# A change to a kernel

A Trainium2 kernel in raw Bass for eight cores. Each change is traced through the code before it is run; then its result is given, and at the end why.

## The inputs

From the reference program:

~~~python
kernel_name = 'mk_cond_resid_d2_seqx_r8_51d876'
~~~

The reference program's inputs, by name, type and shape, before any split over the cores:

~~~text
x: float32 [8, 128, 256]
cond_2048: float32 [8, 256]
L0_cond_Wq: float32 [128, 128]
L0_cond_Wo: float32 [128, 128]
L1_cond_ada_w: float32 [256, 1536]
L1_cond_ada_b: float32 [1536]
L1_cond_qkv_w: float32 [256, 6144]
L1_cond_qkv_b: float32 [6144]
L1_cond_out_w: float32 [2048, 256]
L1_cond_out_b: float32 [256]
L1_cond_ffn_w1: float32 [256, 1024]
L1_cond_ffn_b1: float32 [1024]
L1_cond_ffn_w2: float32 [1024, 256]
L1_cond_ffn_b2: float32 [256]
~~~

## The kernel

This version passes the check below. Parts that the changes do not touch are left out, as marked.

~~~python
from contextlib import ExitStack
import concourse.bass as bass
from concourse import mybir
F32 = mybir.dt.float32
F32R = mybir.dt.float32r
ALU = mybir.AluOpType
ACT = mybir.ActivationFunctionType
AX = mybir.AxisListType
P = 128
CORES = 8
T = 256
D = 128
NH0, DK = 8, 16
NH1, DH = 16, 128
DIM, INNER, MLP = T, NH1 * DH, 4 * T
KT = DIM // P
NEG = 1e30
LN_EPS = 1e-6
HEAD_ROWS = 32
MASK_ROW = DK
MAX_ROW = DK + 1
TILES = 2
TILE_HEADS = NH0 // TILES
HALF_SCALE1 = float(DH) ** -0.25
PAIRS = NH1 // 2
HPG = 4
GROUPS = NH1 // HPG
MB = MLP // P
AT = 4
V_STEPS = (0, 3, 5)
SPLIT_MB = MB - 2
FIRST_BUSY, LN_BUSY = 6, (4, 3)
X_IN, W_REP, ROLES = 0, T, T + TILES * P
FRONT = ROLES + 3
MASK, TEMB, ADA_B, QKV_B, B1 = 0, T, T + 2, T + 14, T + 62
TABLE = T + 70
GATE_ROWS, OUT_B_ROW, B2_ROW = 0, 2 * DIM, 3 * DIM
def row_roles():
    import numpy as np
    t = np.zeros((P, 3), np.float32)
    for j in range(TILE_HEADS):
        o = j * HEAD_ROWS
        t[o:o + DK, 0] = DK ** -0.5
        t[o + MASK_ROW] = NEG, -NEG, 1.0
        t[o + MAX_ROW, 1] = 1.0
    return t
def build_program(nc, front, table, rows, wo_t, ada_w, w_qk, w_v, w_out, w_1, w_2, out):
    ctx = ExitStack()
    with ctx:
        def sb(name, shape, dt=F32):
            return ctx.enter_context(nc.sbuf_tensor(name, shape, dt))
        semaphores = {}
        def s(name):
            if name not in semaphores:
                semaphores[name] = ctx.enter_context(nc.semaphore("s_" + name))
            return semaphores[name]
        head = sb("head", [P, FRONT])
        x_in = head[:, X_IN:X_IN + T]
        w_rep = head[:, W_REP:ROLES].rearrange("p (g n) -> p g n", g=TILES)
        w_q = head[:, W_REP:ROLES].rearrange("p (h r) -> p h r", r=HEAD_ROWS)[:, :, 0:DK]
        role = head[:, ROLES:ROLES + 3]
        tab = sb("tab", [P, TABLE])
        mask_bc = tab[:, MASK:MASK + T]
        rows_bc = sb("rows_bc", [P, 4 * DIM])
        temb = tab[:, TEMB:TEMB + KT]
        qkv_b = tab[:, QKV_B:QKV_B + 3 * NH1]
        ident = sb("ident", [P, P])
        ada = sb("ada", [P, 3, KT, 2 * DIM])
        temb_wide = sb("temb_wide", [P, KT, P])
        mod = sb("mod", [P, 8])
        mod_b = sb("mod_b", [P, 8])
        gate_bc = sb("gate_bc", [P, 2, DIM])
        gate_bias = sb("gate_bias", [P, 2, DIM])
        epsilon = sb("epsilon", [P, 1])
        stats = sb("stats", [P, 2, 6])
        moments = sb("moments", [P, 2, 2])
        deviation = sb("deviation", [P, 2])
        rstd = sb("rstd", [P, 2])
        w_o = sb("w_o", [P, 2, 2, P])
        ones_c = sb("ones_c", [P, 2, 32])
        ones = nc.const_aps.tensor(1.0, [P, P], F32)
# ... lines 82 to 88 left out
        xm = sb("xm", [P, DIM])
# ... lines 90 to 111 left out
        at = sb("at", [P, AT, 2, D])
        x_gate = sb("x_gate", [P, DIM])
        x_base = sb("x_base", [P, DIM])
        hidden = sb("hidden", [P, MB, D])
        hidden_h = sb("hidden_h", [P, MB, D], F32R)
        hidden_l = sb("hidden_l", [P, MB, D], F32R)
        banks = [ctx.enter_context(nc.psum_tensor(f"bank{i}", [P, 512], F32)) for i in range(8)]
        bank_z, bank_values, bank_warm = banks[4:6], banks[6], banks[7]
        bank_sums, bank_context, bank_out0 = (banks[0], banks[4]), (banks[1], banks[5]), banks[6]
        bank_gates, bank_mod = banks[2], (banks[5], banks[0])
        bank_x1 = banks[4:6]
        bank_qk = banks[0:2]
        bank_v = banks[2]
        bank_s = banks[3:5]
        bank_t, bank_o = (banks[5], banks[0]), banks[7]
        bank_a = [banks[6]] * (PAIRS - 2) + [banks[1], banks[2]]
        bank_x2 = banks[3:5]
        bank_h = [banks[i] for i in (0, 1, 2, 5)]
        bank_f = banks[6]
        def three(pe, dst, ah, al, bh, bl, start, stop):
            pe.matmul(dst, al, bh, start=start, stop=False)
            pe.matmul(dst, ah, bl, start=False, stop=False)
            return pe.matmul(dst, ah, bh, start=False, stop=stop)
        def ln_moments(dve, l, src, ready, count):
            dve.wait_ge(ready, count)
            dve.bn_stats(stats[:, l, :], src).then_inc(s(f"ln_sums{l}"), 1)
            dve.wait_ge(s(f"ln_sums{l}"), 1)
            dve.bn_aggr(moments[:, l, :], stats[:, l, :]).then_inc(s(f"ln_moments{l}"), 1)
        def ln_deviation(act, l):
            if l == 0:
                act.wait_ge(s("epsilon"), 1)
            act.wait_ge(s(f"ln_moments{l}"), 1)
            act.activation(deviation[:, l:l + 1], moments[:, l, 1:2], ACT.Sqrt, bias=epsilon[:, :]).then_inc(s(f"ln_deviation{l}"), 1)
        def ln_normal(dve, l, src):
            dve.wait_ge(s(f"ln_deviation{l}"), 1)
            dve.reciprocal(rstd[:, l:l + 1], deviation[:, l:l + 1]).then_inc(s(f"ln_rstd{l}"), 1)
            dve.wait_ge(s(f"ln_rstd{l}"), 1)
            dve.tensor_scalar(xn[:, :], src, moments[:, l, 0:1], rstd[:, l:l + 1],
                              ALU.subtract, ALU.mult).then_inc(s(f"ln_normal{l}"), 1)
        def ln_turn(pe, l, bank):
            pe.wait_ge(s(f"ln_normal{l}"), 1)
            for k in range(KT):
                pe.transpose(bank[k][:, 0:P], xn[:, k * P:(k + 1) * P], ident[:, :]).then_inc(s(f"ln_turned{l}"), 1)
        def ln_modulate_act(act, l, bank, dst):
            act.wait_ge(s("modulation"), l + 1)
            act.wait_ge(s(f"ln_turned{l}"), 1)
            act.activation(dst[:, 0, :], bank[0][:, 0:P], ACT.Identity, bias=mod[:, 4 * l:4 * l + 1],
                           scale=mod[:, 4 * l + 2:4 * l + 3]).then_inc(s(f"ln_modulated{l}"), 1)
        def ln_modulate_dve(dve, l, bank, dst):
            dve.wait_ge(s("modulation"), l + 1)
            dve.wait_ge(s(f"ln_turned{l}"), 2)
            dve.tensor_scalar(dst[:, 1, :], bank[1][:, 0:P], mod[:, 4 * l + 3:4 * l + 4], mod[:, 4 * l + 1:4 * l + 2],
                              ALU.mult, ALU.add).then_inc(s(f"ln_modulated{l}"), 1)
        blk = ctx.enter_context(nc.Block())
        @blk.sync
        def _(sp):
            def load_ada(part):
                sp.dma_start(ada[:, part, :, :].rearrange("p k n -> p (k n)"), ada_w[part]).then_inc(s(f"ld_ada{part}"), 16)
            def load_qk(p):
                sp.dma_start(wqk[:, p, :, :, :].rearrange("p k w n -> p (k w n)"), w_qk[p])\
                  .then_inc(s(f"ld_qk{p}"), 16)
            def load_chunk(what, g):
                dst = (wv if what == "v" else wo)[:, g, :, :].rearrange("p a n -> p (a n)")
                sp.dma_start(dst, (w_v if what == "v" else w_out)[g]).then_inc(s(f"ld_{what}{g}"), 16)
            sp.dma_start(head[:, :], front).then_inc(s("ld_front"), 16)
            sp.dma_start(tab[:, :], table).then_inc(s("ld_table"), 16)
            sp.wait_ge(s("ld_front"), 16)
            load_ada(0)
            sp.dma_start(w_o[:, :, :, :], wo_t).then_inc(s("ld_w_o"), 16)
            load_qk(0)
            load_ada(1)
            load_qk(1)
            load_chunk("v", 0)
            sp.dma_start(rows_bc[:, :], rows.partition_broadcast(P)).then_inc(s("ld_rows"), 16)
            load_chunk("o", 0)
            load_qk(2)
            load_chunk("v", 1)
            load_qk(3)
            load_chunk("o", 1)
            load_qk(4)
            load_chunk("v", 2)
            load_ada(2)
            sp.wait_ge(s("weighed"), 2)
            sp.wait_ge(s("qk_biased"), 2)
            sp.dma_start(w2.rearrange("p m n -> p (m n)"), w_2).then_inc(s("ld_w2"), 16)
            sp.wait_ge(s("qk_biased"), 3)
            load_qk(5)
            load_chunk("o", 2)
            sp.wait_ge(s("qk_biased"), 4)
            load_qk(6)
            load_chunk("v", 3)
            sp.wait_ge(s("qk_biased"), 5)
            load_qk(7)
            load_chunk("o", 3)
            sp.wait_ge(s("qk_biased"), 6)
            sp.dma_start(w1.rearrange("p k n -> p (k n)"), w_1).then_inc(s("ld_w1"), 16)
            sp.wait_ge(s("result"), 1)
            sp.dma_start(out, result[:, :]).then_inc(s("stored"), 16)
            sp.wait_ge(s("stored"), 16)
        @blk.gpsimd
        def _(pool):
            pool.memset(ident[:, :], 0.0).then_inc(s("zeroed"), 1)
            pool.memset(ones_c[:, :, :], 0.0).then_inc(s("zeroed"), 1)
            pool.wait_ge(s("zeroed"), 2)
            pool.affine_select(out=ident[:, :], in_=ident[:, :], compare_op=ALU.not_equal, fill=1.0, base=0,
                               pattern=[[-1, P]], channel_multiplier=1).then_inc(s("constants"), 1)
            for a in range(2):
                pool.memset(ones_c[:, a, 16 * a:16 * a + 16], 1.0).then_inc(s("constants"), 1)
            pool.memset(max_cols[:, :, :, :], 0.0).then_inc(s("max_columns_zeroed"), 1)
            pool.memset(v_cols[:, :, :, :, :], 0.0).then_inc(s("value_columns_zeroed"), 1)
            pool.memset(epsilon[:, :], LN_EPS).then_inc(s("epsilon"), 1)
            pool.wait_ge(s("ld_table"), 16)
            for l in range(2):
                last = pool.tensor_scalar(mod_b[:, 4 * l:4 * l + 4], tab[:, ADA_B + 6 * l:ADA_B + 6 * l + 4], 1.0, 0.0,
                                          ALU.mult, ALU.add)
            last.then_inc(s("mod_b_copied"), 1)
            pool.wait_ge(s("mod_b_copied"), 1)
            scales = mod_b[:, :].rearrange("p (l i) -> p l i", l=2)[:, :, 2:4]
            pool.tensor_scalar(scales, scales, 1.0, None, ALU.add).then_inc(s("mod_b"), 1)
            pool.tensor_scalar(qk_b[:, :].rearrange("p (h w) -> p w h", w=2),
                               qkv_b[:, 0:2 * NH1].rearrange("p (w h) -> p w h", w=2), HALF_SCALE1, None, ALU.mult)                .then_inc(s("qk_bias"), 1)
            pool.wait_ge(s("ln_modulated0"), KT)
            pool.wait_ge(s("gates_read"), 1)
            pool.wait_ge(s("ld_rows"), 16)
            pool.tensor_tensor(gate_bc[:, :, :].rearrange("p g n -> p (g n)"), gate_bc[:, :, :].rearrange("p g n -> p (g n)"),
                               rows_bc[:, GATE_ROWS:GATE_ROWS + 2 * DIM], ALU.add).then_inc(s("gates"), 1)
            pool.wait_ge(s("gates"), 1)
            for g in range(GROUPS):
                pool.wait_ge(s(f"ld_o{g}"), 16)
                pool.tensor_tensor(wo[:, g, :, :], wo[:, g, :, :],
                                   gate_bc[:, 0, :].unsqueeze(1).to_broadcast([P, HPG, DIM]), ALU.mult)\
                    .then_inc(s("weights_gated"), 1)
            for i in range(SPLIT_MB // 2):
                two = slice(2 * i, 2 * i + 2)
                pool.wait_ge(s("w2_gated"), i + 1)
                pool.tensor_scalar(w2_h[:, two, :], w2[:, two, :], 1.0, 0.0, ALU.mult, ALU.add).then_inc(s("w2_high"), 1)
                pool.wait_ge(s("w2_high"), i + 1)
                pool.tensor_tensor(w2_l[:, two, :], w2[:, two, :], w2_h[:, two, :].bitcast(F32), ALU.subtract)\
                    .then_inc(s("w2_split"), 1)
            pool.wait_ge(s("ln_modulated1"), KT)
            pool.wait_ge(s("x_base"), 1)
            pool.tensor_tensor(x_base[:, :], x_base[:, :], x2[:, :], ALU.add).then_inc(s("x_base"), 1)
        @blk.tensor
        def _(pe):
            def keep_busy(n, bank):
                for _ in range(n):
                    pe.matmul(bank[:, 0:P], ones, ones, start=True, stop=True)
            def queries(g):
                if g == 0:
                    pe.wait_ge(s("ld_front"), 16)
                pe.matmul(bank_z[g][:, 0:T], w_rep[:, g, :], x_in[:, :], start=True, stop=True).then_inc(s("queries"), 1)
            def values():
                for k in range(2):
                    mm = pe.matmul(bank_values[:, k * P:(k + 1) * P], x_in[:, k * P:(k + 1) * P], w_q,
                                   start=True, stop=True)
                mm.then_inc(s("values"), 1)
            def scores_qk(g):
                pe.wait_ge(s("right"), g + 1)
                for k in range(2):
                    for j in range(TILE_HEADS):
                        o = HEAD_ROWS * j
                        if g == 1 and k == 0 and j == 2:
                            pe.wait_ge(s("value_columns"), 1)
                        mm = pe.matmul(banks[TILE_HEADS * g + j][:, k * T:(k + 1) * T],
                                       left[o:o + MAX_ROW, g, k * P:(k + 1) * P], right[o:o + MAX_ROW, g, :],
                                       start=True, stop=True)
                        if k == 1:
                            mm.then_inc(s("scores_q"), 1)
            def max_rows(g):
                pe.wait_ge(s("row_max"), TILE_HEADS * (g + 1))
                if g == 0:
                    pe.wait_ge(s("constants"), 3)
                for k in range(2):
                    mm = pe.transpose(banks[TILE_HEADS * g][:, k * P:(k + 1) * P], max_cols[:, g, k, :], ident[:, :])
                mm.then_inc(s("max_rows"), 1)
            def scores_kq(g):
                pe.wait_ge(s("left_with_max"), g + 1)
                if g == 1:
                    pe.wait_ge(s("modulation"), 1)
                for k in range(2):
                    for j in range(TILE_HEADS):
                        o = HEAD_ROWS * j
                        mm = pe.matmul(banks[TILE_HEADS * g + j][:, k * T:(k + 1) * T],
                                       right[o:o + MAX_ROW + 1, g, k * P:(k + 1) * P],
                                       left_max[o:o + MAX_ROW + 1, g, :], start=True, stop=True)
                        if k == 1:
                            mm.then_inc(s("scores_k"), 1)
            def modulation(l, columns):
                for i in columns:
                    for k in range(KT):
                        mm = pe.matmul(bank_mod[l][:, i:i + 1], ada[:, 2 * l, k, i * P:(i + 1) * P], temb[:, k:k + 1],
                                       start=(k == 0), stop=(k == KT - 1))
                mm.then_inc(s("modulation_products"), 1)
            def gates(k):
                if k == 0:
                    pe.wait_ge(s("temb_wide"), 1)
                    pe.wait_ge(s("ld_ada1"), 16)
                pe.matmul(bank_gates[:, :], temb_wide[:, k, :], ada[:, 1, k, :],
                          start=(k == 0), stop=(k == KT - 1)).then_inc(s("gate_products"), 1)
            def weigh(bank, a, k, columns):
                for half in range(2):
                    for j in range(4):
                        h = 4 * a + j
                        mm = pe.matmul(bank[32 * j:32 * j + 32, 0:P], columns(k, h, half),
                                       exp0[:, h, k, half * P:(half + 1) * P],
                                       start=(k == 0 and half == 0), stop=(k == 1 and half == 1))
                return mm
            def sums(a):
                pe.wait_ge(s("exps"), TILE_HEADS * (a + 1))
                for k in range(2):
                    mm = weigh(bank_sums[a], a, k, lambda k, h, half: ones_c[:, half, :])
                mm.then_inc(s("summed"), 1)
            def context(a):
                for k in range(2):
                    mm = weigh(bank_context[a], a, k, lambda k, h, half: v_cols[:, k, h, half, :])
                mm.then_inc(s("weighed"), 1)
            def add_input():
                pe.wait_ge(s("exps"), NH0 - 1)
                pe.matmul(bank_out0[:, 0:T], ident[:, :], x_in[:, :], start=True, stop=False)
            def project(a):
                pe.wait_ge(s("normalised"), a + 1)
                if a == 0:
                    pe.wait_ge(s("ld_w_o"), 16)
                for half in range(2):
                    mm = pe.matmul(bank_out0[:, half * P:(half + 1) * P], w_o[:, a, half, :], context0[:, a, :],
                                   start=False, stop=(a == 1 and half == 1))
                mm.then_inc(s("projected"), 1)
            def busy_after(h, bank):
                pe.wait_ge(s("row_max"), h)
                keep_busy(2, bank)
# ... lines 342 to 347 left out
            scores_qk(1)
            for h in range(TILE_HEADS - 1):
                busy_after(h + 1, banks[h])
            max_rows(0)
            keep_busy(2, banks[1])
            scores_kq(0)
            busy_after(TILE_HEADS + 2, banks[TILE_HEADS + 1])
            pe.wait_ge(s("ld_ada0"), 16)
            modulation(0, (0, 1))
            max_rows(1)
            modulation(0, (2, 3))
            scores_kq(1)
            sums(0)
            context(0)
            add_input()
            sums(1)
            context(1)
            project(0)
            project(1)
            for k in range(KT):
                gates(k)
            keep_busy(1, bank_warm)
            ln_turn(pe, 0, bank_x1)
            keep_busy(2, bank_warm)
            def project_qk(p):
                pe.wait_ge(s(f"ld_qk{p}"), 16)
                if p >= 2:
                    pe.wait_ge(s("qk_biased"), p - 1)
                for w in range(4):
                    for k in range(KT):
                        mm = pe.matmul(bank_qk[p % 2][:, w * D:(w + 1) * D], wqk[:, p, k, w, :], x1[:, k, :],
                                       start=(k == 0), stop=(k == KT - 1))
                mm.then_inc(s("qk_products"), 1)
            def project_v(g):
                pe.wait_ge(s(f"ld_v{g}"), 16)
                if g:
                    pe.wait_ge(s("v_read"), g)
                else:
                    pe.wait_ge(s("gates_read"), 1)
                for k in range(KT):
                    mm = pe.matmul(bank_v[:, :], x1[:, k, :], wv[:, g, k, :], start=(k == 0), stop=(k == KT - 1))
                mm.then_inc(s("v_products"), 1)
            def scores(p):
                if p >= 2:
                    pe.wait_ge(s("exps1"), p - 1)
                pe.wait_ge(s("qk_biased"), p + 1)
                for a in range(2):
                    mm = pe.matmul(bank_s[p % 2][:, a * D:(a + 1) * D], qk[:, p % 2, 2 * a, :], qk[:, p % 2, 2 * a + 1, :],
                                   start=True, stop=True)
                mm.then_inc(s("scores"), 1)
            def turn(p):
                pe.wait_ge(s("probs"), p + 1)
                if 1 <= p < PAIRS - 1:
                    pe.wait_ge(s("probs_t"), p)
                for a in range(2):
                    mm = pe.transpose(bank_t[p // (PAIRS - 1)][:, a * D:(a + 1) * D], prob[:, p % 2, a, :], ident[:, :])
                mm.then_inc(s("probs_turned"), 1)
            def attend(p):
                pe.wait_ge(s("probs_t"), p + 1)
                pe.wait_ge(s("v_read"), p // 2 + 1)
                if p == 0:
                    pe.wait_ge(s("layer0_kept"), 1)
                if 0 < p < PAIRS - 2:
                    pe.wait_ge(s("attention"), p)
                for a in range(2):
                    j = 2 * (p % 2) + a
                    mm = pe.matmul(bank_a[p][:, a * D:(a + 1) * D], v_sb[:, (p // 2) % 2, j * DH:(j + 1) * DH],
                                   prob_t[:, p % 2, a * D:(a + 1) * D], start=True, stop=True)
                mm.then_inc(s("attended"), 1)
            def out_project(p):
                pe.wait_ge(s("attention"), p + 1)
                if p % 2 == 0:
                    pe.wait_ge(s("weights_gated"), p // 2 + 1)
                for a in range(2):
                    mm = pe.matmul(bank_o[:, 0:DIM], at[:, p % AT, a, :], wo[:, p // 2, 2 * (p % 2) + a, :],
                                   start=(p == 0 and a == 0), stop=(p == PAIRS - 1 and a == 1))
                mm.then_inc(s("out_products"), 1)
            pe.wait_ge(s("ln_modulated0"), KT)
            project_qk(0)
            project_qk(1)
            project_v(0)
            scores(0)
            scores(1)
            for p in range(PAIRS - 2):
                project_qk(p + 2)
                turn(p)
                if p in V_STEPS:
                    project_v(1 + V_STEPS.index(p))
# ... lines 436 to 442 left out
            out_project(PAIRS - 4)
            turn(PAIRS - 1)
            out_project(PAIRS - 3)
            attend(PAIRS - 1)
            out_project(PAIRS - 2)
            out_project(PAIRS - 1)
            pe.wait_ge(s("ld_ada2"), 16)
            modulation(1, range(4))
            keep_busy(LN_BUSY[0], bank_h[1])
            ln_turn(pe, 1, bank_x2)
            keep_busy(LN_BUSY[1], bank_h[1])
            def ffn_in(m):
                if m == 0:
                    pe.wait_ge(s("ln_modulated1"), KT)
                    pe.wait_ge(s("ld_w1"), 16)
                if m >= len(bank_h):
                    pe.wait_ge(s("hidden"), m - len(bank_h) + 1)
                for k in range(KT):
                    mm = pe.matmul(bank_h[m % len(bank_h)][:, 0:D], w1[:, k, m * P:(m + 1) * P], x2_t[:, k, :],
                                   start=(k == 0), stop=(k == KT - 1))
                mm.then_inc(s("hidden_products"), 1)
# ... lines 464 to 483 left out
        def _(act):
# ... lines 485 to 489 left out
            def exponentials(h):
                act.wait_ge(s("scores_k"), h + 1)
                act.activation(exp0[:, h, :, :].rearrange("p k t -> p (k t)"), banks[h][:, :], ACT.Exp)\
                   .then_inc(s("exps"), 1)
            def value_columns():
                act.wait_ge(s("values"), 1)
                act.wait_ge(s("value_columns_zeroed"), 1)
                v = bank_values[:, 0:2 * P].rearrange("p (k h e) -> p k h e", k=2, h=NH0)
                for half in range(2):
                    for k in range(2):
                        last = act.activation(v_cols[:, k, :, half, 16 * half:16 * half + 16], v[:, k, :, :], ACT.Copy)
                last.then_inc(s("value_columns"), 1)
            value_columns()
            for h in range(NH0):
                exponentials(h)
            act.activation(warm[:, 2:3], ones[:, 0:1], ACT.Sqrt)
            ln_deviation(act, 0)
            ln_modulate_act(act, 0, bank_x1, x1)
            act.activation(warm[:, 0:1], ones[:, 0:1], ACT.Exp)
            act.wait_ge(s("gate_products"), KT)
            act.activation(gate_bc[:, :, :].rearrange("p g n -> p (g n)"), bank_gates[:, :], ACT.Copy)\
               .then_inc(s("gates_read"), 1)
            act.activation(xm[:, :], bank_out0[:, 0:T], ACT.Copy).then_inc(s("layer0_kept"), 1)
            def softmax_exp(p):
                act.wait_ge(s("row_max1"), p + 1)
                if p >= 2:
                    act.wait_ge(s("probs_turned"), p - 1)
                    act.wait_ge(s("inverse_sums1"), p - 1)
                for a in range(2):
                    last = act.activation(prob[:, p % 2, a, :], bank_s[p % 2][:, a * D:(a + 1) * D], ACT.Exp,
                                          bias=nmax1[:, p % 2, a:a + 1], scale=1.0, accum_out=sum1[:, p % 2, a:a + 1])
                last.then_inc(s("exps1"), 1)
            def values_out(g):
                act.wait_ge(s("v_products"), g + 1)
                if g >= 2:
                    act.wait_ge(s("attended"), 2 * (g - 1))
                act.activation(v_sb[:, g % 2, :], bank_v[:, :], ACT.Copy).then_inc(s("v_read"), 1)
            def probs_out(p):
                act.wait_ge(s("probs_turned"), p + 1)
                if p >= 2:
                    act.wait_ge(s("attended"), p - 1)
                act.activation(prob_t[:, p % 2, :], bank_t[p // (PAIRS - 1)][:, 0:2 * D], ACT.Copy).then_inc(s("probs_t"), 1)
            values_out(0)
            softmax_exp(0)
# ... lines 534 to 537 left out
                    values_out(1 + V_STEPS.index(p))
                if p == PAIRS - 3:
                    probs_out(PAIRS - 2)
                softmax_exp(p + 2)
            probs_out(PAIRS - 1)
            act.activation(warm[:, 3:4], ones[:, 0:1], ACT.Sqrt)
            ln_deviation(act, 1)
            act.activation(warm[:, 1:2], nmax1[:, 0, 0:1], ACT.Gelu)
            ln_modulate_act(act, 1, bank_x2, x2_t)
            for m in range(MB):
                act.wait_ge(s("hidden_products"), m + 1)
                act.activation(hidden[:, m, :], bank_h[m % len(bank_h)][:, 0:D], ACT.Gelu,
                               bias=tab[:, B1 + m:B1 + m + 1], scale=1.0).then_inc(s("hidden"), 1)
        @blk.vector
        def _(dve):
            def left_operand(g):
                dve.wait_ge(s("queries"), g + 1)
                dve.scalar_tensor_tensor(left[:, g, :], bank_z[g][:, 0:T], role[:, 2:3], mask_bc[:, :], ALU.add, ALU.mult)\
                   .then_inc(s("left"), 1)
            def row_max(h):
                g, j = divmod(h, TILE_HEADS)
                if h == 0:
                    dve.wait_ge(s("max_columns_zeroed"), 1)
                dve.wait_ge(s("scores_q"), h + 1)
                dve.tensor_reduce(max_cols[:, g, :, HEAD_ROWS * j + MAX_ROW],
                                  banks[h][:, :].rearrange("p (k t) -> p k t", k=2), AX.X, ALU.max, negate=True)\
                   .then_inc(s("row_max"), 1)
            def left_with_max(g):
                dve.wait_ge(s("max_rows"), g + 1)
                dve.tensor_tensor(left_max[:, g, :], banks[TILE_HEADS * g][:, 0:T], left[:, g, :], ALU.add)\
                   .then_inc(s("left_with_max"), 1)
            def divide(a):
                dve.wait_ge(s("summed"), a + 1)
                dve.reciprocal(inv_sum0[:, a, :], bank_sums[a][:, 0:P]).then_inc(s("inverse_sums"), 1)
                dve.wait_ge(s("inverse_sums"), a + 1)
                dve.wait_ge(s("weighed"), a + 1)
                dve.tensor_tensor(context0[:, a, :], bank_context[a][:, 0:P], inv_sum0[:, a, :], ALU.mult)\
                   .then_inc(s("normalised"), 1)
            def modulation(l):
                dve.wait_ge(s("modulation_products"), 2 + l)
                if l == 0:
                    dve.wait_ge(s("mod_b"), 1)
                dve.tensor_tensor(mod[:, 4 * l:4 * l + 4], bank_mod[l][:, 0:4], mod_b[:, 4 * l:4 * l + 4], ALU.add)\
                   .then_inc(s("modulation"), 1)
            dve.wait_ge(s("ld_table"), 16)
            for g in range(TILES):
                left_operand(g)
            for h in range(TILE_HEADS + 1):
                row_max(h)
            left_with_max(0)
            for h in range(TILE_HEADS + 1, NH0):
                row_max(h)
            left_with_max(1)
            modulation(0)
            dve.tensor_copy(temb_wide[:, :, :], temb[:, :].unsqueeze(2).to_broadcast([P, KT, P])).then_inc(s("temb_wide"), 1)
            divide(0)
            divide(1)
            ln_moments(dve, 0, bank_out0[:, 0:T], s("projected"), 2)
            ln_normal(dve, 0, bank_out0[:, 0:T])
            ln_modulate_dve(dve, 0, bank_x1, x1)
            def qk_biased(p):
                dve.wait_ge(s("qk_products"), p + 1)
                if p >= 2:
                    dve.wait_ge(s("scores"), p - 1)
                if p == 0:
                    dve.wait_ge(s("qk_bias"), 1)
                dve.scalar_tensor_tensor(qk[:, p % 2, :, :], bank_qk[p % 2][:, :].rearrange("p (w n) -> p w n", w=4), HALF_SCALE1,
                                         qk_b[:, 4 * p:4 * p + 4].unsqueeze(2).to_broadcast([P, 4, D]), ALU.mult, ALU.add)                   .then_inc(s("qk_biased"), 1)
            def softmax_max(p):
                dve.wait_ge(s("scores"), p + 1)
                if p >= 2:
                    dve.wait_ge(s("exps1"), p - 1)
                dve.tensor_reduce(nmax1[:, p % 2, :], bank_s[p % 2][:, 0:2 * D].rearrange("p (a t) -> p a t", a=2),
                                  AX.X, ALU.max, negate=True).then_inc(s("row_max1"), 1)
            def softmax_divide(p):
                dve.wait_ge(s("exps1"), p + 1)
                dve.reciprocal(inv1[:, p % 2, :], sum1[:, p % 2, :]).then_inc(s("inverse_sums1"), 1)
                dve.wait_ge(s("inverse_sums1"), p + 1)
                dve.tensor_tensor(prob[:, p % 2, :, :], prob[:, p % 2, :, :],
                                  inv1[:, p % 2, :].unsqueeze(2).to_broadcast([P, 2, D]), ALU.mult)\
                   .then_inc(s("probs"), 1)
            def attention_biased(p):
                dve.wait_ge(s("attended"), p + 1)
                if p >= AT:
                    dve.wait_ge(s("out_products"), p - AT + 1)
                dve.tensor_tensor(at[:, p % AT, :, :], bank_a[p][:, 0:2 * D].rearrange("p (a n) -> p a n", a=2),
                                  qkv_b[:, 2 * NH1 + 2 * p:2 * NH1 + 2 * p + 2].unsqueeze(2).to_broadcast([P, 2, D]),
                                  ALU.add).then_inc(s("attention"), 1)
            for p in range(2):
                qk_biased(p)
            softmax_max(0)
            softmax_divide(0)
            softmax_max(1)
            qk_biased(2)
            softmax_divide(1)
            def gate_biases():
                dve.wait_ge(s("gates"), 1)
                dve.tensor_tensor(gate_bias[:, :, :], gate_bc[:, :, :],
                                  rows_bc[:, OUT_B_ROW:].rearrange("p (g n) -> p g n", g=2), ALU.mult)\
                   .then_inc(s("gate_bias"), 1)
            def gate_w2(i):
                if i == 0:
                    dve.wait_ge(s("ld_w2"), 16)
                two = slice(2 * i, 2 * i + 2)
                dve.tensor_tensor(w2[:, two, :], w2[:, two, :], gate_bc[:, 1, :].unsqueeze(1).to_broadcast([P, 2, DIM]),
                                  ALU.mult).then_inc(s("w2_gated"), 1)
            def residuals():
                dve.wait_ge(s("gate_bias"), 1)
                dve.wait_ge(s("layer0_kept"), 1)
                dve.tensor_tensor(x_gate[:, :], xm[:, :], gate_bias[:, 0, :], ALU.add).then_inc(s("x_gate"), 1)
                dve.tensor_tensor(x_base[:, :], xm[:, :], gate_bias[:, 1, :], ALU.add).then_inc(s("x_base"), 1)
            for p in range(PAIRS - 2):
                if p:
                    qk_biased(p + 2)
                if p == 0:
                    gate_biases()
                elif p <= MB // 2:
                    gate_w2(p - 1)
                else:
                    residuals()
                softmax_max(p + 2)
                attention_biased(p)
                softmax_divide(p + 2)
            attention_biased(PAIRS - 2)
            attention_biased(PAIRS - 1)
            dve.wait_ge(s("out_products"), PAIRS)
            dve.wait_ge(s("x_gate"), 1)
            dve.tensor_tensor(x2[:, :], bank_o[:, 0:DIM], x_gate[:, :], ALU.add).then_inc(s("attention_out"), 1)
            ln_moments(dve, 1, x2[:, :], s("attention_out"), 1)
            ln_normal(dve, 1, x2[:, :])
            modulation(1)
            ln_modulate_dve(dve, 1, bank_x2, x2_t)
            for m in range(SPLIT_MB):
                dve.wait_ge(s("hidden"), m + 1)
                dve.tensor_copy(hidden_h[:, m, :], hidden[:, m, :]).then_inc(s("hidden_high"), 1)
                dve.wait_ge(s("hidden_high"), m + 1)
                dve.tensor_tensor(hidden_l[:, m, :], hidden[:, m, :], hidden_h[:, m, :].bitcast(F32), ALU.subtract)\
                   .then_inc(s("hidden_low"), 1)
            dve.wait_ge(s("ffn_products"), 1)
            dve.wait_ge(s("x_base"), 2)
            dve.tensor_tensor(result[:, :], bank_f[:, 0:DIM], x_base[:, :], ALU.add).then_inc(s("result"), 1)
def lay_out(inputs):
    import numpy as np
    c = np.ascontiguousarray
    i = {k: np.asarray(v) for k, v in inputs.items()}
    wq_t = i["L0_cond_Wq"].T
    rep = np.zeros((P, NH0, HEAD_ROWS), np.float32)
    rep[:, :, 0:DK] = wq_t.reshape(P, NH0, DK)
    wo_t = np.zeros((4, 2, DK, 2, 2, D), np.float32)
    for half in range(2):
        wo_t[:, half, :, :, half, :] = i["L0_cond_Wo"].T.reshape(2, 4, DK, D).transpose(1, 2, 0, 3)
    ada_w = i["L1_cond_ada_w"].reshape(KT, P, 6, DIM)[:, :, [0, 1, 2, 5, 3, 4]].reshape(KT, P, 3, 2 * DIM).transpose(2, 1, 0, 3)
    ada_w = ada_w.reshape(3, P, KT * 2 * DIM)
    qkv = i["L1_cond_qkv_w"].reshape(KT, P, 3, NH1, DH)
    w_qk = qkv[:, :, 0:2].reshape(KT, P, 2, PAIRS, 2, DH).transpose(3, 1, 0, 4, 2, 5).reshape(PAIRS, P, KT * 4 * DH)
    w_v = qkv[:, :, 2].reshape(KT, P, GROUPS, HPG * DH).transpose(2, 1, 0, 3).reshape(GROUPS, P, KT * HPG * DH)
    w_out = i["L1_cond_out_w"].reshape(GROUPS, HPG, DH, DIM).transpose(0, 2, 1, 3).reshape(GROUPS, P, HPG * DIM)
    shared = {
        "wo_t": wo_t.reshape(P, 2, 2, D),
        "ada_w": c(ada_w),
        "w_qk": c(w_qk), "w_v": c(w_v), "w_out": c(w_out),
        "w_1": c(i["L1_cond_ffn_w1"].reshape(KT, P, MLP).transpose(1, 0, 2).reshape(P, KT * MLP)),
        "w_2": c(i["L1_cond_ffn_w2"].reshape(MB, P, DIM).transpose(1, 0, 2).reshape(P, MB * DIM)),
        "rows": np.concatenate([i["L1_cond_ada_b"][2 * DIM:3 * DIM], i["L1_cond_ada_b"][5 * DIM:6 * DIM],
                                i["L1_cond_out_b"], i["L1_cond_ffn_b2"]]),
    }
    cores = []
    for b in range(CORES):
        front = np.concatenate([i["x"][b], rep.reshape(P, TILES * P), row_roles()], axis=1)
        table = np.concatenate([
            np.broadcast_to(i["cond_2048"][b], (P, T)), i["cond_2048"][b].reshape(KT, P).T,
            i["L1_cond_ada_b"].reshape(12, P).T, i["L1_cond_qkv_b"].reshape(3 * NH1, DH).T,
            i["L1_cond_ffn_b1"].reshape(MB, P).T], axis=1)
        cores.append({"front": c(front), "table": c(table), **shared})
    return cores
def kernel(**inputs):
# ... lines 714 to 718 left out
    aps = {n: nc.dram_tensor(n + "_dram", a.shape, mybir.dt.from_np(a.dtype), kind="ExternalInput").ap()
           for n, a in cores[0].items()}
    aps["out"] = nc.dram_tensor("out_dram", (D, DIM), F32, kind="ExternalOutput").ap()
# ... lines 722 to 726 left out
~~~

## The check

Each version is built for the chip and then run in the instruction-level simulator with its race detector on. The run must end, and the outputs must be finite and agree with the reference within bounds. A version can fail by a data race, a semaphore race, a deadlock, NaN or inf, wrong values, a read of memory that it has not written, or a refusal by the build. The simulator fills memory that was never written with NaN and refuses most reads of bytes that still belong to an earlier tile.

## Change 1, to the kernel above

~~~diff
--- before.py
+++ after.py
@@ -22,6 +22,8 @@
 TILES = 2
 TILE_HEADS = NH0 // TILES
 HALF_SCALE1 = float(DH) ** -0.25
+ROW = 32
+ROWS = P // ROW
 PAIRS = NH1 // 2
 HPG = 4
 GROUPS = NH1 // HPG
@@ -34,7 +36,6 @@
 FRONT = ROLES + 3
 MASK, TEMB, ADA_B, QKV_B, B1 = 0, T, T + 2, T + 14, T + 62
 TABLE = T + 70
-GATE_ROWS, OUT_B_ROW, B2_ROW = 0, 2 * DIM, 3 * DIM
 def row_roles():
     import numpy as np
     t = np.zeros((P, 3), np.float32)
@@ -61,16 +62,17 @@
         role = head[:, ROLES:ROLES + 3]
         tab = sb("tab", [P, TABLE])
         mask_bc = tab[:, MASK:MASK + T]
-        rows_bc = sb("rows_bc", [P, 4 * DIM])
+        row_b = sb("row_b", [P, 2, P])
         temb = tab[:, TEMB:TEMB + KT]
         qkv_b = tab[:, QKV_B:QKV_B + 3 * NH1]
         ident = sb("ident", [P, P])
         ada = sb("ada", [P, 3, KT, 2 * DIM])
-        temb_wide = sb("temb_wide", [P, KT, P])
+        temb_wide = sb("temb_wide", [P, KT, ROW])
+        mod_rows = sb("mod_rows", [P, 2, P])
+        gate_rows = sb("gate_rows", [P, 2, P])
         mod = sb("mod", [P, 8])
         mod_b = sb("mod_b", [P, 8])
         gate_bc = sb("gate_bc", [P, 2, DIM])
-        gate_bias = sb("gate_bias", [P, 2, DIM])
         epsilon = sb("epsilon", [P, 1])
         stats = sb("stats", [P, 2, 6])
         moments = sb("moments", [P, 2, 2])
@@ -118,7 +120,7 @@
         banks = [ctx.enter_context(nc.psum_tensor(f"bank{i}", [P, 512], F32)) for i in range(8)]
         bank_z, bank_values, bank_warm = banks[4:6], banks[6], banks[7]
         bank_sums, bank_context, bank_out0 = (banks[0], banks[4]), (banks[1], banks[5]), banks[6]
-        bank_gates, bank_mod = banks[2], (banks[5], banks[0])
+        bank_rows, bank_mod, bank_gates = (banks[0], banks[3], banks[0]), (banks[1], banks[5]), banks[7]
         bank_x1 = banks[4:6]
         bank_qk = banks[0:2]
         bank_v = banks[2]
@@ -182,7 +184,7 @@
             load_ada(1)
             load_qk(1)
             load_chunk("v", 0)
-            sp.dma_start(rows_bc[:, :], rows.partition_broadcast(P)).then_inc(s("ld_rows"), 16)
+            sp.dma_start(row_b[:, :, :].rearrange("p a n -> p (a n)"), rows).then_inc(s("ld_rows"), 16)
             load_chunk("o", 0)
             load_qk(2)
             load_chunk("v", 1)
@@ -228,13 +230,13 @@
             pool.wait_ge(s("mod_b_copied"), 1)
             scales = mod_b[:, :].rearrange("p (l i) -> p l i", l=2)[:, :, 2:4]
             pool.tensor_scalar(scales, scales, 1.0, None, ALU.add).then_inc(s("mod_b"), 1)
+            pool.tensor_scalar(temb_wide[:, :, :], temb[:, :].unsqueeze(2).to_broadcast([P, KT, ROW]), 1.0, None, ALU.mult)\
+                .then_inc(s("temb_wide"), 1)
             pool.tensor_scalar(qk_b[:, :].rearrange("p (h w) -> p w h", w=2),
                                qkv_b[:, 0:2 * NH1].rearrange("p (w h) -> p w h", w=2), HALF_SCALE1, None, ALU.mult)                .then_inc(s("qk_bias"), 1)
             pool.wait_ge(s("ln_modulated0"), KT)
-            pool.wait_ge(s("gates_read"), 1)
-            pool.wait_ge(s("ld_rows"), 16)
-            pool.tensor_tensor(gate_bc[:, :, :].rearrange("p g n -> p (g n)"), gate_bc[:, :, :].rearrange("p g n -> p (g n)"),
-                               rows_bc[:, GATE_ROWS:GATE_ROWS + 2 * DIM], ALU.add).then_inc(s("gates"), 1)
+            pool.wait_ge(s("rows_read"), 2)
+            pool.tensor_tensor(gate_rows[:, 1, :], gate_rows[:, 0, :], row_b[:, 1, :], ALU.mult).then_inc(s("gate_bias_rows"), 1)
             pool.wait_ge(s("gates"), 1)
             for g in range(GROUPS):
                 pool.wait_ge(s(f"ld_o{g}"), 16)
@@ -286,8 +288,6 @@
                 mm.then_inc(s("max_rows"), 1)
             def scores_kq(g):
                 pe.wait_ge(s("left_with_max"), g + 1)
-                if g == 1:
-                    pe.wait_ge(s("modulation"), 1)
                 for k in range(2):
                     for j in range(TILE_HEADS):
                         o = HEAD_ROWS * j
@@ -296,18 +296,36 @@
                                        left_max[o:o + MAX_ROW + 1, g, :], start=True, stop=True)
                         if k == 1:
                             mm.then_inc(s("scores_k"), 1)
-            def modulation(l, columns):
-                for i in columns:
-                    for k in range(KT):
-                        mm = pe.matmul(bank_mod[l][:, i:i + 1], ada[:, 2 * l, k, i * P:(i + 1) * P], temb[:, k:k + 1],
-                                       start=(k == 0), stop=(k == KT - 1))
-                mm.then_inc(s("modulation_products"), 1)
-            def gates(k):
-                if k == 0:
+            def rows_of(part, last=True):
+                if part == 0:
                     pe.wait_ge(s("temb_wide"), 1)
-                    pe.wait_ge(s("ld_ada1"), 16)
-                pe.matmul(bank_gates[:, :], temb_wide[:, k, :], ada[:, 1, k, :],
-                          start=(k == 0), stop=(k == KT - 1)).then_inc(s("gate_products"), 1)
+                pe.wait_ge(s(f"ld_ada{part}"), 16)
+                for k in range(KT):
+                    for j in range(ROWS):
+                        mm = pe.matmul(bank_rows[part][ROW * j:ROW * (j + 1), 0:P], temb_wide[:, k, :],
+                                       ada[:, part, k, j * P:(j + 1) * P], start=(k == 0), stop=(last and k == KT - 1))
+                if last:
+                    mm.then_inc(s("rows"), 1)
+            def gate_rows_of():
+                rows_of(1, last=False)
+                pe.wait_ge(s("ld_rows"), 16)
+                for j in range(ROWS):
+                    mm = pe.matmul(bank_rows[1][ROW * j:ROW * (j + 1), 0:P], ones[ROW * j:ROW * j + 1, 0:ROW],
+                                   row_b[ROW * j:ROW * j + 1, 0, :], start=False, stop=True)
+                mm.then_inc(s("rows"), 1)
+            def turn_modulation(l):
+                pe.wait_ge(s("rows_read"), 1 if l == 0 else 3)
+                pe.transpose(bank_mod[l][:, 0:P], mod_rows[:, l, :], ident[:, :]).then_inc(s("modulation_turned"), 1)
+            def spread(a):
+                if a == 0:
+                    pe.wait_ge(s("rows_read"), 2)
+                else:
+                    pe.wait_ge(s("gate_bias_rows"), 1)
+                    pe.wait_ge(s("gates"), 1)
+                for j in range(ROWS):
+                    mm = pe.matmul(bank_gates[:, j * P:(j + 1) * P], ones[ROW * j:ROW * j + 1, :],
+                                   gate_rows[ROW * j:ROW * j + 1, a, :], start=True, stop=True)
+                mm.then_inc(s("spread"), 1)
             def weigh(bank, a, k, columns):
                 for half in range(2):
                     for j in range(4):
@@ -351,11 +369,10 @@
             max_rows(0)
             keep_busy(2, banks[1])
             scores_kq(0)
-            busy_after(TILE_HEADS + 2, banks[TILE_HEADS + 1])
-            pe.wait_ge(s("ld_ada0"), 16)
-            modulation(0, (0, 1))
+            for h in range(TILE_HEADS + 1, NH0 - 1):
+                busy_after(h + 1, banks[h])
             max_rows(1)
-            modulation(0, (2, 3))
+            keep_busy(2, banks[5])
             scores_kq(1)
             sums(0)
             context(0)
@@ -364,9 +381,10 @@
             context(1)
             project(0)
             project(1)
-            for k in range(KT):
-                gates(k)
-            keep_busy(1, bank_warm)
+            rows_of(0)
+            gate_rows_of()
+            turn_modulation(0)
+            keep_busy(2, bank_warm)
             ln_turn(pe, 0, bank_x1)
             keep_busy(2, bank_warm)
             def project_qk(p):
@@ -382,8 +400,6 @@
                 pe.wait_ge(s(f"ld_v{g}"), 16)
                 if g:
                     pe.wait_ge(s("v_read"), g)
-                else:
-                    pe.wait_ge(s("gates_read"), 1)
                 for k in range(KT):
                     mm = pe.matmul(bank_v[:, :], x1[:, k, :], wv[:, g, k, :], start=(k == 0), stop=(k == KT - 1))
                 mm.then_inc(s("v_products"), 1)
@@ -416,6 +432,8 @@
                 mm.then_inc(s("attended"), 1)
             def out_project(p):
                 pe.wait_ge(s("attention"), p + 1)
+                if p == 0:
+                    pe.wait_ge(s("x_base"), 1)
                 if p % 2 == 0:
                     pe.wait_ge(s("weights_gated"), p // 2 + 1)
                 for a in range(2):
@@ -425,7 +443,9 @@
             pe.wait_ge(s("ln_modulated0"), KT)
             project_qk(0)
             project_qk(1)
+            spread(0)
             project_v(0)
+            spread(1)
             scores(0)
             scores(1)
             for p in range(PAIRS - 2):
@@ -446,8 +466,8 @@
             attend(PAIRS - 1)
             out_project(PAIRS - 2)
             out_project(PAIRS - 1)
-            pe.wait_ge(s("ld_ada2"), 16)
-            modulation(1, range(4))
+            rows_of(2)
+            turn_modulation(1)
             keep_busy(LN_BUSY[0], bank_h[1])
             ln_turn(pe, 1, bank_x2)
             keep_busy(LN_BUSY[1], bank_h[1])
@@ -502,14 +522,18 @@
             value_columns()
             for h in range(NH0):
                 exponentials(h)
+            def read_rows(part, dst):
+                act.wait_ge(s("rows"), part + 1)
+                act.activation(dst, bank_rows[part][:, 0:P], ACT.Copy).then_inc(s("rows_read"), 1)
             act.activation(warm[:, 2:3], ones[:, 0:1], ACT.Sqrt)
+            read_rows(0, mod_rows[:, 0, :])
             ln_deviation(act, 0)
             ln_modulate_act(act, 0, bank_x1, x1)
+            read_rows(1, gate_rows[:, 0, :])
             act.activation(warm[:, 0:1], ones[:, 0:1], ACT.Exp)
-            act.wait_ge(s("gate_products"), KT)
-            act.activation(gate_bc[:, :, :].rearrange("p g n -> p (g n)"), bank_gates[:, :], ACT.Copy)\
-               .then_inc(s("gates_read"), 1)
             act.activation(xm[:, :], bank_out0[:, 0:T], ACT.Copy).then_inc(s("layer0_kept"), 1)
+            act.wait_ge(s("spread"), 1)
+            act.activation(gate_bc[:, :, :].rearrange("p g n -> p (g n)"), bank_gates[:, :], ACT.Copy).then_inc(s("gates"), 1)
             def softmax_exp(p):
                 act.wait_ge(s("row_max1"), p + 1)
                 if p >= 2:
@@ -541,6 +565,7 @@
                 softmax_exp(p + 2)
             probs_out(PAIRS - 1)
             act.activation(warm[:, 3:4], ones[:, 0:1], ACT.Sqrt)
+            read_rows(2, mod_rows[:, 1, :])
             ln_deviation(act, 1)
             act.activation(warm[:, 1:2], nmax1[:, 0, 0:1], ACT.Gelu)
             ln_modulate_act(act, 1, bank_x2, x2_t)
@@ -574,11 +599,11 @@
                 dve.tensor_tensor(context0[:, a, :], bank_context[a][:, 0:P], inv_sum0[:, a, :], ALU.mult)\
                    .then_inc(s("normalised"), 1)
             def modulation(l):
-                dve.wait_ge(s("modulation_products"), 2 + l)
+                dve.wait_ge(s("modulation_turned"), l + 1)
                 if l == 0:
                     dve.wait_ge(s("mod_b"), 1)
-                dve.tensor_tensor(mod[:, 4 * l:4 * l + 4], bank_mod[l][:, 0:4], mod_b[:, 4 * l:4 * l + 4], ALU.add)\
-                   .then_inc(s("modulation"), 1)
+                dve.tensor_tensor(mod[:, 4 * l:4 * l + 4], bank_mod[l][:, 0:P].rearrange("p (j r) -> p j r", j=ROWS)[:, :, 0],
+                                  mod_b[:, 4 * l:4 * l + 4], ALU.add).then_inc(s("modulation"), 1)
             dve.wait_ge(s("ld_table"), 16)
             for g in range(TILES):
                 left_operand(g)
@@ -588,12 +613,11 @@
             for h in range(TILE_HEADS + 1, NH0):
                 row_max(h)
             left_with_max(1)
-            modulation(0)
-            dve.tensor_copy(temb_wide[:, :, :], temb[:, :].unsqueeze(2).to_broadcast([P, KT, P])).then_inc(s("temb_wide"), 1)
             divide(0)
             divide(1)
             ln_moments(dve, 0, bank_out0[:, 0:T], s("projected"), 2)
             ln_normal(dve, 0, bank_out0[:, 0:T])
+            modulation(0)
             ln_modulate_dve(dve, 0, bank_x1, x1)
             def qk_biased(p):
                 dve.wait_ge(s("qk_products"), p + 1)
@@ -630,11 +654,6 @@
             softmax_max(1)
             qk_biased(2)
             softmax_divide(1)
-            def gate_biases():
-                dve.wait_ge(s("gates"), 1)
-                dve.tensor_tensor(gate_bias[:, :, :], gate_bc[:, :, :],
-                                  rows_bc[:, OUT_B_ROW:].rearrange("p (g n) -> p g n", g=2), ALU.mult)\
-                   .then_inc(s("gate_bias"), 1)
             def gate_w2(i):
                 if i == 0:
                     dve.wait_ge(s("ld_w2"), 16)
@@ -642,19 +661,17 @@
                 dve.tensor_tensor(w2[:, two, :], w2[:, two, :], gate_bc[:, 1, :].unsqueeze(1).to_broadcast([P, 2, DIM]),
                                   ALU.mult).then_inc(s("w2_gated"), 1)
             def residuals():
-                dve.wait_ge(s("gate_bias"), 1)
+                dve.wait_ge(s("spread"), 2)
                 dve.wait_ge(s("layer0_kept"), 1)
-                dve.tensor_tensor(x_gate[:, :], xm[:, :], gate_bias[:, 0, :], ALU.add).then_inc(s("x_gate"), 1)
-                dve.tensor_tensor(x_base[:, :], xm[:, :], gate_bias[:, 1, :], ALU.add).then_inc(s("x_base"), 1)
+                dve.tensor_tensor(x_gate[:, :], bank_gates[:, 0:DIM], xm[:, :], ALU.add).then_inc(s("x_gate"), 1)
+                dve.tensor_tensor(x_base[:, :], bank_gates[:, DIM:2 * DIM], xm[:, :], ALU.add).then_inc(s("x_base"), 1)
             for p in range(PAIRS - 2):
                 if p:
                     qk_biased(p + 2)
                 if p == 0:
-                    gate_biases()
+                    residuals()
                 elif p <= MB // 2:
                     gate_w2(p - 1)
-                else:
-                    residuals()
                 softmax_max(p + 2)
                 attention_biased(p)
                 softmax_divide(p + 2)
@@ -698,8 +715,9 @@
         "w_qk": c(w_qk), "w_v": c(w_v), "w_out": c(w_out),
         "w_1": c(i["L1_cond_ffn_w1"].reshape(KT, P, MLP).transpose(1, 0, 2).reshape(P, KT * MLP)),
         "w_2": c(i["L1_cond_ffn_w2"].reshape(MB, P, DIM).transpose(1, 0, 2).reshape(P, MB * DIM)),
-        "rows": np.concatenate([i["L1_cond_ada_b"][2 * DIM:3 * DIM], i["L1_cond_ada_b"][5 * DIM:6 * DIM],
-                                i["L1_cond_out_b"], i["L1_cond_ffn_b2"]]),
+        "rows": c(np.repeat(np.concatenate([i["L1_cond_ada_b"][2 * DIM:3 * DIM], i["L1_cond_ada_b"][5 * DIM:6 * DIM],
+                                            i["L1_cond_out_b"], i["L1_cond_ffn_b2"]])
+                            .reshape(2, ROWS, P).transpose(1, 0, 2).reshape(ROWS, 2 * P), ROW, axis=0)),
     }
     cores = []
     for b in range(CORES):
~~~

### Trace

1. Hunks in order.
- Constants: `ROW = 32` and `ROWS = 4` come in; `GATE_ROWS` and its companions go.
- SBUF: `row_b`, `mod_rows` and `gate_rows` ([P,2,128] each) come in; `temb_wide` shrinks to [P,2,32]; `rows_bc` and `gate_bias` go.
- PSUM: `bank_rows` = banks 0, 3, 0; `bank_mod` = banks 1, 5; `bank_gates` = bank 7, which is also `bank_warm` and `bank_o`.
- SP: `rows` is loaded into `row_b`.
- Pool: it writes `temb_wide` and the product rows in `gate_rows[:, 1, :]`; the bias add goes.
- PE: `rows_of`, `gate_rows_of`, `turn_modulation` and `spread` replace `modulation` and `gates`. The waits on `modulation` and on `gates_read` go, a wait on `x_base` comes in, and the busy matmuls move.
- ACT: `read_rows` three times; the `gate_bc` copy now increments `gates`.
- DVE: `modulation` reads turned columns and moves after `ln_normal`; `residuals` reads bank 7 at p=0.
- Host: `rows` becomes [128, 256].

2. Is the host layout right? 1024 values reshape to [2,4,128], transpose to [4,2,128], flatten to [4,256], and each row repeats 32 times. Partition 32j thus holds gate-bias chunk j in `row_b[:,0,:]`, and chunk j of out_b followed by b2 in `row_b[:,1,:]`. The sizes match.

3. Are the modulation values right? `rows_of(0)` puts chunk j in partitions 32j to 32j+31 of bank 0. After the transpose, column 32j+r holds chunk j, and `rearrange("p (j r) -> p j r", j=ROWS)[:, :, 0]` takes columns 0, 32, 64, 96, giving [P,4]. The chunks are shift 0, shift 1, scale 0, scale 1, the order `mod` uses. `mod_b` supplies the bias and the +1.

4. Do the accumulation groups disturb each other? For k=0 `start` is set at j=0..3 in four different quadrants; k=1 then adds in each. The Trainium skill's PSUM page says a zero region is a bank by the quadrants written, so j=1 does not clear j=0. In `gate_rows_of` the ones matmul has `start=False` over the same quadrant and columns, whose bits are set, and adds the bias.

5. Semaphore counts. `rows` reaches 1 in `rows_of(0)`; `rows_of(1, last=False)` adds none; the bias matmuls make it 2; `rows_of(2)` makes it 3. `read_rows(part)` waits 1, 2, 3, and `rows_read` follows. `turn_modulation` waits 1 and 3, `spread(0)` waits 2. All agree. `modulation_turned` goes 1, 2 against `l + 1`.

6. Can the early chain lock? PE at `turn_modulation(0)` needs ACT's `read_rows(0)`, which precedes `ln_deviation(act, 0)` and needs only `rows` 1. DVE then waits `ln_deviation0`, then `modulation_turned` 1. `spread(0)` needs `read_rows(1)`, which needs `rows` 2, already issued. `spread(1)` needs `gates` from ACT, which waits `spread` 1, and `gate_bias_rows` from Pool, which waits `ln_modulated0` 2 and `rows_read` 2. Neither waits on `spread(1)`, so there is no cycle.

7. Bank reuse before layer 1.
- Bank 0: `rows_of(0)` follows `project(0)`, whose `normalised` 1 comes after the reads of `bank_sums[0]`.
- Bank 1: the same wait covers `bank_context[0]`.
- Bank 3: `sums(0)` waited `exps` 4, so head 3 is read.
- Bank 7: `sums(1)` waited `exps` 8.
- Bank 1 is next written by `project_qk(1)`, after `ln_modulated0` 2, which follows DVE's read.
- Bank 3 is next written by `scores(0)`, after `rows_read` 2.
- Bank 2: `project_v(0)` lost its `gates_read` wait, but the gates no longer live there and head 2's exponential is behind `exps` 8.

8. Busy matmuls: h=5 waits `row_max` 6 and writes bank 5, read by row_max(5); h=6 waits 7 and writes bank 6. After `max_rows(1)`, which waits 8, bank 5 is free. The removed `modulation` wait in `scores_kq(1)` guarded old readings of bank 5 and is no longer needed.

9. Late banks: `rows_of(2)` writes bank 0 after `attend(PAIRS - 1)`, whose `probs_t` 8 follows ACT's last read there. `turn_modulation(1)` uses bank 5, last read by `probs_out(6)`. `ffn_in` starts after `ln_modulated1` 2, hence after both reads.

10. Do moved reads keep their order? `gate_w2` reads `gate_bc` without waiting for `gates`; DVE's `dve.wait_ge(s("spread"), 2)` covers it, since `spread(1)` waited `gates` 1. Pool reads `row_b` behind `rows_read` 2, which follows PE's `ld_rows` wait. `out_project(0)` overwrites bank 7 behind `x_base` 1, incremented after both bank 7 reads on the FIFO DVE queue. Pool's own increment to 2 needs 1 first.

11. Operands: the residual adds take one PSUM and one SBUF input. Pool touches SBUF only. Start partitions 0, 32, 64, 96 are legal tile rows, as in `left[o:o + MAX_ROW, ...]`.

12. What do the four matmuls of `spread` do in the array? `ones[ROW * j:ROW * j + 1, :]` and `gate_rows[ROW * j:ROW * j + 1, a, :]` contract one partition, starting at 0, 32, 64, 96: four different row tiles. M is 128, so each writes all four quadrants. The output `bank_gates[:, j * P:(j + 1) * P]` is bank 7 at columns 0, 128, 256, 384. No wait lies between them; only the last carries an increment.

13. Does PE queue order settle that? The TensorE page says matmuls in distinct row groups run concurrently, starting about 4 ns apart, though they end in program order. The PSUM page adds that two TensorE writes from different row tiles of one tiling mode into one bank and quadrant collide, with an error at four or more fp32 columns, and that software must keep them apart. Disjoint columns do not help, because the collision goes by bank and quadrant. Here each write has 128 columns.

14. Is the same true elsewhere? `gate_rows_of` also uses row tiles 32j, but writes partitions 32j to 32j+31, one quadrant per tile, so those do not meet. `scores_qk` and `scores_kq` send each j to its own bank `banks[TILE_HEADS * g + j]`. `rows_of` uses all 128 rows. Only `spread` has the conflict, in both calls.

15. The left-out `ffn_out` and `kernel` lines decide nothing found here. Values, counts and cross-engine order all hold. The remaining fault is the row-tile conflict in bank 7, met first at `spread(0)` between j=0 and j=1, with no line ordering the two. Whether the check models this pairing of two PE writes is the uncertainty; if it does, the forecast is a PSUM bank conflict, counted as a data race.

Verdict before the run: it fails with a data race (chance of passing: 39 in 100).

### Result

The version failed with a data race.

~~~text
PsumBankConflict: PSUM bank conflict (core 0): PE WRITE(bank7) and the earlier PE WRITE(bank7) both use PSUM bank 7, partitions 0-31, and nothing orders them: the earlier instruction is PE instruction #174 and engine PE is only synchronized with PE instructions through #155. PSUM collision: two Tensor Engine matmuls from different row tiles (stationary operands at SBUF partitions 0 and 32, tiling mode 32x128) write the same PSUM bank quadrant (partitions 0-127 and 0-127) without ordering. The PE array runs different row tiles of one tiling mode concurrently; on trn2 this is NRT error 1004 (PSUM_COLLISION) at 4 or more fp32 columns per matmul and silently wrong sums at 1-2 columns.
Prior Instruction I-339 :  PE Matmult wait:S[s_rows_read]>=2 out=[dt.float32@bank7_set:[[512, 128], [1, 128]]] in=[dt.float32@gate_rows_set:[[256, 1], [1, 128]], dt.float32@const-float32-1.0_set:[[1, 1], [0, 128]]] start_tensor_calc=True stop_tensor_calc=True tile_size=(32, 128) tile_position=(0, 0) 
Current Instruction I-340 :  PE Matmult out=[dt.float32@bank7_set+128:[[512, 128], [1, 128]]] in=[dt.float32@gate_rows_set+8192:[[256, 1], [1, 128]], dt.float32@const-float32-1.0_set+32:[[1, 1], [0, 128]]] start_tensor_calc=True stop_tensor_calc=True tile_size=(32, 128) tile_position=(32, 0) 
~~~

## Trying a fix

Steps 12 and 13 found this: I-339 and I-340 are `spread(0)` at j=0 and j=1, row tiles (0, 0) and (32, 0), both writing partitions 0-127 of bank 7. A completion wait between neighbouring matmuls must order them; one loop serves both calls.

~~~diff
--- before.py
+++ after.py
@@ -326,4 +326,7 @@
                     mm = pe.matmul(bank_gates[:, j * P:(j + 1) * P], ones[ROW * j:ROW * j + 1, :],
                                    gate_rows[ROW * j:ROW * j + 1, a, :], start=True, stop=True)
+                    if j < ROWS - 1:
+                        mm.then_inc(s("spread_part"), 1)
+                        pe.wait_ge(s("spread_part"), (ROWS - 1) * a + j + 1)
                 mm.then_inc(s("spread"), 1)
             def weigh(bank, a, k, columns):
~~~

Each row tile now starts after the previous one has completed. `spread_part` counts 1 to 3 in the first call and 4 to 6 in the second, while the last matmul still raises `spread` to 1 and 2. The `gates` wait orders the two calls. One more semaphore is used and every new wait follows its own increment, so no deadlock arises. A second fault behind the first remains possible, but the recount of banks and counts shows none. Chance of passing: 89 in 100.

The patched version passed the check.

The run confirms that the three waits in each call of `spread` close the conflict and that the `spread_part` counts neither deadlock nor race; the patched version was not run on a chip. The patch cures the fault, because each wait holds back the next row tile until the previous matmul completes. It gives up the overlap of the four row tiles and keeps the rest of the change. The printed lines show no other place to mend.

## Why change 1 failed

The rule comes from the message and from the Trainium skill's PSUM page: two matmuls from different row tiles of one tiling mode may not write the same PSUM bank and quadrant unless something orders them. Before the change, `gates` contracted all 128 partitions of `temb_wide`, so its matmuls into one bank had no different row tiles to run at once.

A chip would meet the collision: the page reports error 1004 as measured at four or more fp32 columns, and here there are 128. This kernel was not run on a chip.

The trace in hindsight. Steps 12 and 13 decided it, and they hold. The pair that step 15 named, j=0 and j=1 of `spread(0)`, is the pair that the check reported. The first result settles the doubt in step 15: the checker does model two PE writes from different row tiles. It also agrees with step 14 as far as it goes, since PE work issued before `spread(0)`, `gate_rows_of` among it, raised no error. The failing run never reached `spread(1)`; its conflict rests on the same lines. The patched version ran both calls with the waits in place and showed no second fault, which bears out the counts and bank reuse of steps 5 to 10.

When a change adds matmuls that contract fewer than 128 rows from different start partitions and so fall into different row tiles, check that no two row tiles of one tiling mode write one PSUM bank and quadrant without a completion wait or an explicit drain between them; disjoint columns and PE queue order are not enough.
